# Mamba scan, mixture of experts, differential attention and expert-gated attention layers

A Trainium2 kernel in raw Bass, and a series of changes to it. Each change is traced through the code, then its result is given.

The kernel keeps four batches of 1024 tokens in `X` and runs four blocks over them: a Mamba scan, a top-two mixture of experts, a differential attention, and an attention whose projections and feed-forward are gated by experts. Python generators append `Step` objects to one list per engine, and `merge` interleaves two generators by a virtual clock that their `yield` values advance. Each step names the steps it must follow; a compute step that others follow raises its engine's semaphore, and each DMA raises the semaphore it was given by 16. Buffers are `Slot` objects, often in a `Ring`, whose `free` list holds the steps that the next writer must wait for. Between the phases, `barrier_tokens()` returns the last step of each compute queue, so that `WB`, `MA`, `BIG` and `HR` can be reused.

## The inputs

The reference program's inputs, by name, type and shape:

~~~text
L0_attn_x: float32 [4, 1024, 128]
L0_attn_W_in: float32 [512, 128]
L0_attn_conv_w: float32 [256, 1, 3]
L0_attn_conv_b: float32 [256]
L0_attn_W_xproj: float32 [40, 256]
L0_attn_W_dt: float32 [256, 8]
L0_attn_b_dt: float32 [256]
L0_attn_A_log: float32 [256, 16]
L0_attn_D: float32 [256]
L0_attn_W_out: float32 [128, 256]
L0_ffn_gate_w: float32 [8, 128]
L0_ffn_W1: float32 [8, 128, 512]
L0_ffn_b1: float32 [8, 512]
L0_ffn_W2: float32 [8, 512, 128]
L0_ffn_b2: float32 [8, 128]
L0_ffn_sW1: float32 [128, 512]
L0_ffn_sb1: float32 [512]
L0_ffn_sW2: float32 [512, 128]
L0_ffn_sb2: float32 [128]
L1_attn_Wq: float32 [128, 512]
L1_attn_Wkv: float32 [128, 1024]
L1_attn_Wout: float32 [512, 128]
L1_attn_lambda_q1: float32 [32]
L1_attn_lambda_k1: float32 [32]
L1_attn_lambda_q2: float32 [32]
L1_attn_lambda_k2: float32 [32]
L1_attn_gamma: float32 [64]
L1_ffn_ln1_w: float32 [128]
L1_ffn_ln1_b: float32 [128]
L1_ffn_ln2_w: float32 [128]
L1_ffn_ln2_b: float32 [128]
L1_ffn_smha_sim: float32 [128, 8]
L1_ffn_smha_gates: float32 [8]
L1_ffn_q_proj: float32 [8, 128, 128]
L1_ffn_k_proj: float32 [8, 128, 128]
L1_ffn_v_proj: float32 [8, 128, 128]
L1_ffn_o_proj: float32 [8, 128, 128]
L1_ffn_moe_sim: float32 [128, 8]
L1_ffn_moe_gates: float32 [8]
L1_ffn_w1: float32 [8, 128, 128]
L1_ffn_w2: float32 [8, 128, 128]
~~~

## The kernel

This version passes the check below. Parts that the changes do not touch are left out, as marked.

~~~python
import math
from contextlib import ExitStack
import numpy as np
import concourse.bass as bass
from concourse import mybir
F32 = mybir.dt.float32
F16 = mybir.dt.float16
BF16 = mybir.dt.bfloat16
U32 = mybir.dt.uint32
ALU = mybir.AluOpType
ACT = mybir.ActivationFunctionType
AX = mybir.AxisListType.X
NB, T, C = 4, 1024, 128
NT = T // 128
LAMBDA_INIT = 0.8 - 0.6 * math.exp(-0.3)
PARAMS = {
    "x": (NB * T, C), "winT": (128, 512), "convw": (128, 2, 3), "convb": (128, 2),
    "wx": (128, 2, 104), "wdt": (8, 256), "bdt": (128, 2), "alog": (128, 2, 16), "dcol": (128, 2),
    "woT": (128, 2, 128),
    "gwT": (128, 8), "w1": (128, 9, 512), "b1": (128, 9, 4), "w2": (128, 9, 4, 128), "b2": (9, 128),
    "wqk": (128, 1024), "wv": (128, 512), "wout": (128, 4, 128), "lam": (4, 32), "gam": (128, 1),
    "lnp": (4, 128), "sims": (128, 2, 8), "gates": (2, 8),
# ... lines 23 to 25 left out
class Step:
    def __init__(self, queue, emit, after, sem=None):
        self.queue, self.emit, self.after, self.sem = queue, emit, after, sem
        self.awaited, self.count = False, 0
class Slot:
    def __init__(self, ap):
        self.ap, self.free = ap, []
class Ring:
    def __init__(self, aps):
        self.slots, self.n = [Slot(a) for a in aps], 0
    def take(self):
        s = self.slots[self.n % len(self.slots)]
        self.n += 1
        return s
def flat(xs):
    out = []
    for x in xs:
        if isinstance(x, (list, tuple)):
            out += flat(x)
        elif x is not None:
            out.append(x)
    return out
def program(nc, d, out, phases="MFAD"):
    ctx = ExitStack()
    with ctx:
        def sb(name, shape, dt=F32):
            return ctx.enter_context(nc.sbuf_tensor(name, shape, dt))[tuple(slice(None) for _ in shape)]
        def sem(name):
            return ctx.enter_context(nc.semaphore(name))
        ps = [ctx.enter_context(nc.psum_tensor(f"ps{i}", [128, 1024], F32)) for i in range(4)]
        bank = [Slot(ps[i // 2][:, 512 * (i % 2):512 * (i % 2) + 512]) for i in range(8)]
        queues = {q: [] for q in ("pe", "act", "dve", "pool", "sp")}
        own = {q: sem("s_" + q) for q in queues}
        def add(q, emit, *after, sem=None):
            s = Step(q, emit, flat(after), sem)
            for a in s.after:
                a.awaited = True
            queues[q].append(s)
            return s
        def mm(o, l, r, st, sp, *after):
            return add("pe", lambda e: e.matmul(o, l, r, start=st, stop=sp), *after)
        def tr(o, i, idn, *after):
            return add("pe", lambda e: e.transpose(o, i, idn), *after)
        def act(o, i, f, *after, bias=0.0, scale=1.0, acc=None):
            if f == ACT.Copy:
                return add("act", lambda e: e.activation(o, i, f, scale=scale), *after)
            return add("act", lambda e: e.activation(o, i, f, bias=bias, scale=scale, accum_out=acc), *after)
        def tt(o, a, b, op, *after, q="dve"):
            return add(q, lambda e: e.tensor_tensor(o, a, b, op), *after)
        def ts(o, a, s1, s2, op0, op1, *after, q="dve"):
            if op1 is None:
                return add(q, lambda e: e.tensor_scalar(o, a, s1, None, op0), *after)
            return add(q, lambda e: e.tensor_scalar(o, a, s1, s2, op0, op1), *after)
        def stt(o, a, s, b, op0, op1, *after):
            return add("dve", lambda e: e.scalar_tensor_tensor(out=o, in0=a, scalar=s, in1=b, op0=op0, op1=op1),
                       *after)
        def cp(o, a, *after, q="dve"):
            return add(q, lambda e: e.tensor_copy(o, a), *after)
        def red(o, a, op, *after, negate=False):
            return add("dve", lambda e: e.tensor_reduce(o, a, AX, op, negate=negate), *after)
        def recip(o, a, *after):
            return add("dve", lambda e: e.reciprocal(o, a), *after)
        def dma(o, i, s, *after, q="sp"):
            return add(q, lambda e: e.dma_start(o, i), *after, sem=s)
        def fill(o, v, *after, q="dve"):
            return add(q, lambda e: e.memset(o, v), *after)
        X = sb("X", [128, 32, 128])
# ... lines 93 to 95 left out
        SEL = sb("sel", [128, 4096], BF16)
# ... lines 97 to 107 left out
        BIG = sb("BIG", [128, 9216])
        WB = sb("WB", [128, 9216])
        s_x = [sem(f"s_x{b}") for b in range(NB)]
        s_c = sem("s_c")
        consts = []
        def load(dst, name, view=None):
            consts.append(dma(dst, d[name] if view is None else view, s_c))
        xin = d["x"].rearrange("(n p) c -> p n c", p=128)
# ... lines 116 to 130 left out
        K = consts[-1]
# ... lines 132 to 136 left out
        st_ring = Ring([sb(f"st{i}", [128, 8, 10]) for i in range(4)])
        def layernorm(src, deps, dst, dst_free):
            n = len(src)
            s = st_ring.take()
            st, fr = s.ap, s.free
            a = [add("dve", (lambda j: lambda e: e.bn_stats(st[:, j, 0:6], src[j]))(j), deps[j], fr)
                 for j in range(n)]
            g = [add("dve", (lambda j: lambda e: e.bn_aggr(st[:, j, 6:8], st[:, j, 0:6]))(j), a[j])
                 for j in range(n)]
            e1 = ts(st[:, 0:n, 8:9], st[:, 0:n, 7:8], 1e-5, None, ALU.add, None, g[-1], q="pool")
            e2 = tt(st[:, 0:n, 9:10], st[:, 0:n, 8:9], half[:, 0, 0:n].rearrange("p (n o) -> p n o", o=1),
                    ALU.pow, e1, H0, q="pool")
            yield 3
            o = [ts(dst[j], src[j], st[:, j, 6:7], st[:, j, 9:10], ALU.subtract, ALU.mult, e2, dst_free)
                 for j in range(n)]
            s.free = [o[-1]]
            return o
        big = Ring([BIG[:, 1024 * i:1024 * i + 1024] for i in range(9)])
        ln_buf = Ring([sb(f"lnb{i}", [128, 8, 128]) for i in range(2)])
        xT_ring = Ring([sb(f"xT{i}", [128, 1024]) for i in range(2)])
        def transposes(src, deps, dstslot, banks, ev="act"):
            fr = dstslot.free
            toks = []
            n = len(src)
            for h in range((n + 3) // 4):
                bk = banks[h % len(banks)]
                m = min(4, n - 4 * h)
                t = [tr(bk.ap[:, 128 * j:128 * j + 128], src[4 * h + j], ident[:, :], deps[4 * h + j], K,
                        bk.free) for j in range(m)]
                o, i = dstslot.ap[:, 512 * h:512 * h + 128 * m], bk.ap[:, 0:128 * m]
                if ev == "act":
                    c = act(o, i, ACT.Copy, t[-1], fr)
                else:
                    c = cp(o, i, t[-1], fr)
                bk.free = [c]
                toks.append(c)
            return toks, t[-1]
        def tiles_of(b):
            return [X[:, 8 * b + j, :] for j in range(8)]
        def residual(src, deps, b, src_slots, q="dve"):
            s = ln_buf.take()
            o = yield from layernorm(src, deps, [s.ap[:, j, :] for j in range(8)], s.free)
            for sl in src_slots:
                sl.free = [o[-1]]
            r = tt(X[:, 8 * b:8 * b + 8, :], X[:, 8 * b:8 * b + 8, :], s.ap[:, :, :], ALU.add, o[-1], xtok[b], q=q)
            s.free = [r]
            xtok[b] = [r]
            return r
        MA = sb("MA", [128, 5 * 2048 + 2052])
# ... lines 186 to 188 left out
        BC = sb("bc", [128, 3072], BF16)
# ... lines 190 to 193 left out
        A_OK = ts(aneg[:, :], aneg[:, :], -1.0, None, ALU.mult, None, a1)
        S_OK = []
# ... lines 196 to 200 left out
        def mamba(b):
            B = bank[0:4]
# ... lines 203 to 299 left out
            def row(n, k):
                for h in range(2):
                    m = mm(ps[k][:, 512 * h:512 * h + 512], sel[:, 16 * k + n, :], bc[:, 0, 512 * h:512 * h + 512],
                           True, True, bcok, S_OK, B[2 * k].free, B[2 * k + 1].free)
                return m
            def decay(n):
                da = [big.take() for _ in range(2)]
                return da, [act(da[c].ap, dl[:, c, :], ACT.Exp, dd[c], da[c].free, A_OK,
                                scale=aneg[:, 16 * c + n:16 * c + n + 1]) for c in range(2)]
# ... lines 309 to 314 left out
                def scan(c):
                    o, a0 = db[c].ap, da[c].ap
                    return add("dve", lambda e: e.tensor_tensor_scan(o, a0, o, 0.0, ALU.mult, ALU.add),
                               ta[c], tb[c])
# ... lines 319 to 348 left out
            mfree["zs"] = [t[1]]
            deps = []
            for j in range(8):
                for c in range(2):
                    m = mm(ps[0][:, 128 * j:128 * j + 128], yy[:, c, 128 * j:128 * j + 128],
                           small["woT"][:, c, :], c == 0, c == 1, t[c], B[0].free, B[1].free)
                deps.append(m)
                if j % 2:
                    yield 0.9
            mfree["yy"] = [m]
            yield 2
            yield from residual([ps[0][:, 128 * j:128 * j + 128] for j in range(8)], [deps[3]] * 4 + [deps[7]] * 4, b, B[0:2])
            done.add(b)
            yield 8
        w1 = WB[:, 0:4608].rearrange("p (e f) -> p e f", e=9)
        w2 = WB[:, 4608:9216].rearrange("p (e f h) -> p e f h", e=9, f=4)
        HR = sb("HR", [128, 4096])
        OS = sb("OS", [128, 256])
        hr = Ring([HR[:, 512 * i:512 * i + 512] for i in range(8)])
        acc_r = Ring([sb(f"acc{i}", [128, 8, 128]) for i in range(1)])
        gbuf = Ring([sb(f"g{i}", [128, 8, 64]) for i in range(1)])
        gidx = Ring([sb(f"gi{i}", [128, 8, 8], U32) for i in range(2)])
        combT = sb("combT", [9, 1024])
        cfree = []
        def top2(lg, deps, out0, out1, mx, g8, free):
            gi = gidx.take()
            lt = []
            a = [add("dve", (lambda j: lambda e: e.max(mx[:, j, :], lg[:, j, :]))(j), deps, free)
                 for j in range(8)]
            lt = [add("dve", (lambda j: lambda e: e.max_index(gi.ap[:, j, :], mx[:, j, :], lg[:, j, :]))(j),
                      a[j], gi.free) for j in range(8)]
            f = cp(g8, gi.ap[:, :, :], lt)
            gi.free = [f]
            io = iota8[:, :].rearrange("p (o e) -> p o e", o=1).to_broadcast([128, 8, 8])
            r0 = tt(out0, io, g8[:, :, 0:1].to_broadcast([128, 8, 8]), ALU.is_equal, f, K)
            r1 = tt(out1, io, g8[:, :, 1:2].to_broadcast([128, 8, 8]), ALU.is_equal, f)
            return r0, r1, a
        UC = 1.1
        DC = 1.1
        def moe(b):
            MB, YB = bank[4:6], bank[6:8]
            while b not in done:
                yield 1
            s = ln_buf.take()
            o = yield from layernorm(tiles_of(b), [xtok[b]] * 8, [s.ap[:, j, :] for j in range(8)], s.free)
            yield 6
            xs = xT_ring.take()
            xt, last = transposes([s.ap[:, j, :] for j in range(8)], o, xs, MB)
            s.free = [last]
            yield 2
            bk = YB[0]
            for j in range(8):
                m = mm(bk.ap[:, 8 * j:8 * j + 8], xs.ap[:, 128 * j:128 * j + 128], small["gwT"][:, :], True, True,
                       xt, bk.free)
            gs = gbuf.take()
            g = gs.ap
            G = lambda i: g[:, :, 8 * i:8 * i + 8]
            lg = cp(G(0), bk.ap[:, 0:64].rearrange("p (j e) -> p j e", e=8), m, gs.free)
            bk.free = [lg]
            yield 2
            t0, t1, a = top2(G(0), lg, G(2), G(3), G(1), G(4), gs.free)
            r = tt(G(5)[:, :, 0:1], G(1)[:, :, 1:2], G(1)[:, :, 0:1], ALU.subtract, a)
            r = act(G(5)[:, :, 1:2], G(5)[:, :, 0:1], ACT.Exp, r)
            yield 3
            r1 = ts(G(5)[:, :, 2:3], G(5)[:, :, 1:2], 1.0, None, ALU.add, None, r)
            r2 = recip(G(5)[:, :, 3:4], G(5)[:, :, 2:3], r1)
            r3 = tt(G(5)[:, :, 4:5], G(5)[:, :, 3:4], G(5)[:, :, 1:2], ALU.mult, r2)
            c1 = tt(G(2), G(2), G(5)[:, :, 3:4].to_broadcast([128, 8, 8]), ALU.mult, r2, t0)
            c2 = tt(G(3), G(3), G(5)[:, :, 4:5].to_broadcast([128, 8, 8]), ALU.mult, r3, t1)
            c3 = tt(G(6), G(2), G(3), ALU.add, c1, c2)
            c4 = fill(G(7), 1.0, gs.free)
            comb = g[:, :, 48:57]
            for h in range(2):
                bk = YB[h]
                for j in range(4):
                    m = tr(bk.ap[0:9, 128 * j:128 * j + 128], comb[:, 4 * h + j, :], ident[:, :], c3, c4, bk.free)
                ct = act(combT[:, 512 * h:512 * h + 512], bk.ap[0:9, :], ACT.Copy, m, cfree)
                bk.free = [ct]
# ... lines 427 to 446 left out
            def combine(k):
                h, e = plan[k]
                bk, m = YB[k % 2], got[k]
                if e == 8:
                    t = act(ac.ap[:, 4 * h:4 * h + 4, :], bk.ap.rearrange("p (j c) -> p j c", c=128), ACT.Copy,
                            m, ac.free)
                    for j in range(4):
                        accs[4 * h + j] = t
                else:
                    for j in range(4):
                        J = 4 * h + j
                        t = accs[J] = stt(ac.ap[:, J, :], bk.ap[:, 128 * j:128 * j + 128],
                                          G(6)[:, J, e:e + 1], ac.ap[:, J, :], ALU.mult, ALU.add, m, accs[J], c3)
                bk.free = [t]
            hid, got = {}, {}
            for k, (h, e) in enumerate(plan + [(None, None)] * 2):
                if k < 18:
                    hid[k] = []
                    for f in range(4):
                        bk = MB[f % 2]
                        m = mm(bk.ap, w1[:, e, 128 * f:128 * f + 128], xs.ap[:, 512 * h:512 * h + 512], True, True,
                               xt[h], bk.free, W_F)
                        hb = hr.take()
                        t = act(hb.ap, bk.ap, ACT.Gelu, m, hb.free, bias=small["b1"][:, e, f:f + 1])
                        bk.free = [t]
                        hid[k].append((hb, t))
                        yield UC
                    xs.free = [m]
                if k > 1:
                    combine(k - 2)
                if 1 <= k <= 18:
                    yield from down(k - 1)
                yield DC
            md = got[17]
            cfree[:] = [md]
            yield from residual([ac.ap[:, j, :] for j in range(8)], accs, b, [ac])
            gs.free = [accs[-1]]
            yield 6
        WA = {}
        wqk = WB[:, 0:1024]
        wv = WB[:, 1024:1536]
        wout = WB[:, 1536:2048].rearrange("p (c n) -> p c n", c=4)
        lsc = sb("lsc", [128, 8])
        def attention_setup():
            j1 = tt(BIG[:, 0:32], lam[:, 0, :], lam[:, 1, :], ALU.mult, K, [s.free for s in big.slots])
            j2 = tt(BIG[:, 32:64], lam[:, 2, :], lam[:, 3, :], ALU.mult)
            r1 = red(lsc[:, 0:1], BIG[:, 0:32], ALU.add, j1)
            r2 = red(lsc[:, 1:2], BIG[:, 32:64], ALU.add, j2)
            x = act(lsc[:, 2:4], lsc[:, 0:2], ACT.Exp, r1, r2)
            y = tt(lsc[:, 4:5], lsc[:, 3:4], lsc[:, 2:3], ALU.subtract, x)
            z = ts(lsc[:, 5:6], lsc[:, 4:5], -LAMBDA_INIT, None, ALU.add, None, y)
            w = ts(wout, wout, small["gam"][:, 0:1], 1.0 - LAMBDA_INIT, ALU.mult, ALU.mult, WA["w"])
            WA["lam"], WA["wout"] = z, w
            WA["free"] = [r1, r2]
        def score_operands(b, g):
# ... lines 502 to 529 left out
            V = WA["V"].take()
# ... lines 531 to 581 left out
            def at(u, g):
                yield u
                for _ in g:
                    yield 0
# ... lines 586 to 599 left out
            def a0(i):
                sq = WA["sq"].take()
                q[i] = [sq, tt(sq.ap, o[:, i, :], o[:, i, :], ALU.mult, ot[i], sq.free, q="pool")]
            def a1(i):
                rb = WA["rb"].take()
                sq, t = q[i]
                t = red(rb.ap[:, 0, :], sq.ap.rearrange("p (h d) -> p h d", d=64), ALU.add, t, rb.free)
                sq.free = [t]
                t = ts(rb.ap[:, 1, :], rb.ap[:, 0, :], 1.0 / 64, None, ALU.mult, None, t, q="pool")
                t = tt(rb.ap[:, 2, :], rb.ap[:, 1, :], half[:, 1, 0:8], ALU.pow, t, H1, q="pool")
                t = ts(rb.ap[:, 3, :], rb.ap[:, 2, :], 1e-8, None, ALU.add, None, t, q="pool")
                q[i] = [rb, t]
            def a2(i):
                rb, t = q[i]
                t = recip(rb.ap[:, 4, :], rb.ap[:, 3, :], t)
                t = tt(o[:, i, :].rearrange("p (h d) -> p h d", d=64), o[:, i, :].rearrange("p (h d) -> p h d", d=64),
                       rb.ap[:, 4, :].rearrange("p (h o) -> p h o", o=1).to_broadcast([128, 8, 64]), ALU.mult, t)
                rb.free = [t]
                q[i] = t
            def a3(i):
                os = WA["oT"].take()
                bk = WA["ob"].take()
                for c in range(4):
                    x = tr(bk.ap[:, 128 * c:128 * c + 128], o[:, i, 128 * c:128 * c + 128], ident[:, :], q[i], bk.free)
                tk = act(os.ap, bk.ap, ACT.Copy, x, os.free)
                bk.free = [tk]
                q[i] = [os, tk, x]
            def a4(i):
                os, tk, x = q[i]
                bk = WA["ob"].take()
                for c in range(4):
                    m = mm(bk.ap[:, 0:128], os.ap[:, 128 * c:128 * c + 128], wout[:, c, :], c == 0, c == 3, tk,
                           WA["wout"], bk.free)
                os.free = [m]
                deps.append(act(y.ap[:, i, :], bk.ap[:, 0:128], ACT.Copy, m, y.free))
                bk.free = [deps[-1]]
                q[i] = x
# ... lines 637 to 656 left out
        def attention():
            units = [(b, g, i, pp) for b in range(NB) for g in range(4) for i in range(8) for pp in range(2)]
            per = 64
            O, ots, extra, rec = {}, {}, [], {}
            def scores(n, s_):
                b, g, i, pp = units[n]
                r = rec[n]
# ... lines 664 to 678 left out
            def sums(n):
                r, q = rec[n], rec[n - 1]
                L = r["L"].ap
                r["r"] = q["r"] = recip(L[:, 8:12], L[:, 4:8], r["e"], q["e"])
                c = tt(L[:, 12:14], L[:, 4:6], L[:, 10:12], ALU.mult, r["r"], q="pool")
                r["c"] = q["c"] = ts(L[:, 14:16], L[:, 12:14], lsc[:, 5:6], None, ALU.mult, None, c, WA["lam"],
                                     q="pool")
            def difference(n):
                r = rec[n]
                L, P, pp = r["L"].ap, r["P"], n % 2
                a, z, c = P[0].ap, P[1].ap, L[:, 14 + pp:15 + pp]
                x = ts(z[:, W:1024], z[:, W:1024], c, None, ALU.mult, None, r["c"], q="pool")
                x = tt(a[:, W:1024], a[:, W:1024], z[:, W:1024], ALU.add, x, q="pool")
                y = stt(a[:, 0:W], z[:, 0:W], c, a[:, 0:W], ALU.mult, ALU.add, r["c"])
                P[1].free = [x, y]
                r["D"] = [y] * (W // 128) + [x] * (8 - W // 128)
            def turn(n):
                r = rec[n]
                D = r["P"][0].ap
                dt_ = r["DT"] = WA["DT"].take()
                for k in range(8):
                    x = tr(ps[2][:, 128 * k:128 * k + 128], D[:, 128 * k:128 * k + 128], ident[:, :], r["D"][k],
                           bank[4].free, bank[5].free)
                e = act(dt_.ap, ps[2][:, :], ACT.Copy, x, dt_.free)
                bank[4].free = bank[5].free = [e]
                r["tk"] = e
                r["P"][0].free = [x]
            def weigh(n):
                b, g, i, pp = units[n]
                r = rec[n]
                V = r["V"]
                ob = bank[6]
                for k in range(8):
                    y = mm(ob.ap[64 * pp:64 * pp + 64, 0:128], V.ap[:, k, 64 * pp:64 * pp + 64],
                           r["DT"].ap[:, 128 * k:128 * k + 128], k == 0, k == 7, r["tk"], V.ready, ob.free)
                r["DT"].free = [y]
                r["y"] = y
                V.free = [y]
            def gather(n):
                os = WA["os"].take()
                e = act(os.ap, bank[6].ap[:, 0:128], ACT.Copy, rec[n]["y"], rec[n - 1]["y"], os.free)
                bank[6].free = [e]
                rec[n]["os"] = (os, e)
# ... lines 722 to 743 left out
            N = len(units)
            W, TL = 768, 4
# ... lines 746 to 748 left out
            def advance(n):
                nonlocal want
                if want is None or want > n:
                    return False
                want = next(prep, None)
                return True
            def tail(odd):
                if not extra:
                    return
                b, g, (i, ob) = extra[0]
                if settled[b] <= i and i or (ob and not odd):
                    return
                v = next(g, None)
                if v is None:
                    extra.pop(0)
                else:
                    extra[0][2] = v
            for n in range(N + 8):
# ... lines 767 to 780 left out
                if n < N:
                    scores(n, 1)
                if 0 <= n - 7 < N and n % 2 == 0:
                    settle(n - 7)
                if 0 <= n - TL - 1 < N:
                    weigh(n - TL - 1)
                if 0 <= n - 2 < N:
                    difference(n - 2)
                advance(n)
                tail(n % 2 == 1)
                if n % 64 < 8 or n % 64 > 52:
                    tail(n % 2 == 1)
            assert want is None
            WA["ob"].slots = [bank[i] for i in (7, 0, 1, 2, 3)]
            while extra:
                tail(True)
        wqkv3 = WB[:, 0:3072].rearrange("p (a e h) -> p a e h", a=3, e=8)
        wo3 = WB[:, 3072:4096].rearrange("p (e h) -> p e h", e=8)
        w13 = WB[:, 4096:5120].rearrange("p (e h) -> p e h", e=8)
        w23 = WB[:, 5120:6144].rearrange("p (e h) -> p e h", e=8)
        simn = sb("simn", [128, 2, 8])
        sgm = sb("sgm", [128, 2, 8])
        ones = sb("ones", [128, 128])
        WD = {}
        ones_t = fill(ones[:, :], 1.0)
        def experts_setup():
            sq = tt(lsq[:, 0:16], small["sims"][:, :, :].rearrange("p a e -> p (a e)"),
                    small["sims"][:, :, :].rearrange("p a e -> p (a e)"), ALU.mult, K)
            m = mm(bank[0].ap[:, 0:16], ones[:, :], lsq[:, 0:16], True, True, sq, ones_t, bank[0].free)
            a = act(lsq[:, 16:32], bank[0].ap[:, 0:16], ACT.Copy, m)
            bank[0].free = [a]
            p = tt(lsq[:, 32:48], lsq[:, 16:32], half[:, 1, 0:16], ALU.pow, a, H1, q="pool")
            q_ = ts(lsq[:, 48:64], lsq[:, 32:48], 1e-12, None, ALU.max, None, p)
            r = recip(lsq[:, 32:48], lsq[:, 48:64], q_)
            WD["sim"] = tt(simn[:, :, :].rearrange("p a e -> p (a e)"),
                           small["sims"][:, :, :].rearrange("p a e -> p (a e)"), lsq[:, 32:48], ALU.mult, r)
            e1 = act(sgm[:, :, :].rearrange("p a e -> p (a e)"), gts[:, :, :].rearrange("p a e -> p (a e)"), ACT.Exp,
                     K, scale=-1.0)
            e2 = ts(sgm[:, :, :], sgm[:, :, :], 1.0, None, ALU.add, None, e1)
            WD["sgm"] = recip(sgm[:, :, :], sgm[:, :, :], e2)
        lsq = sb("lsq", [128, 64])
        def affine_ln(src, deps, w, dst, free):
            o = yield from layernorm(src, deps, [dst[:, j, :] for j in range(8)], free)
            wb = lnp[:, w:w + 1, :].to_broadcast([128, 8, 128])
            bb = lnp[:, w + 1:w + 2, :].to_broadcast([128, 8, 128])
            t = tt(dst, dst, wb, ALU.mult, o, K)
            return tt(dst, dst, bb, ALU.add, t)
        def gating(n1, dep, n1T, dT, which, bk, gs, scratch):
            g = gs.ap
            G = lambda i: g[:, :, 8 * i:8 * i + 8]
# ... lines 831 to 844 left out
            bk.free = [l1]
            WD["logits"] = m
            l2 = tt(G(0), G(0), sgm[:, which:which + 1, :].to_broadcast([128, 8, 8]), ALU.subtract, l1, WD["sgm"])
            t0, t1, a = top2(G(0), l2, G(2), G(3), G(1), G(4), gs.free)
            oh = tt(G(2), G(2), G(3), ALU.add, t0, t1)
            ina = ts(G(7)[:, :, 4:5], G(1)[:, :, 0:1], 0.0, None, ALU.is_le, None, a)
            po = tt(G(2), G(2), G(7)[:, :, 4:5].to_broadcast([128, 8, 8]), ALU.mult, oh, ina)
            mk = ts(G(3), G(0), 0.0, None, ALU.is_gt, None, oh)
            mk = tt(G(3), G(3), G(2), ALU.add, mk, po)
            mx = ts(G(7)[:, :, 5:6], G(1)[:, :, 0:1], 0.0, None, ALU.max, None, a)
            e = ts(G(4), G(0), 0.0, None, ALU.max, None, t0, t1)
            e = tt(G(4), G(4), G(7)[:, :, 5:6].to_broadcast([128, 8, 8]), ALU.subtract, e, mx)
            e = act(G(5), G(4), ACT.Exp, e)
            yield 2
            e = tt(G(5), G(5), G(3), ALU.mult, e, mk)
            sm = red(G(7)[:, :, 6:7], G(5), ALU.add, e)
            sm = recip(G(7)[:, :, 7:8], G(7)[:, :, 6:7], sm)
            return G(6), tt(G(6), G(5), G(7)[:, :, 7:8].to_broadcast([128, 8, 8]), ALU.mult, sm)
        OFF = 20
        YQ = 0.9
        YA = 1.0
        YO = 0.9
        YM = 0.8
        def soft(b, k):
            R = WD["stream"][k]
            hs, n1, q1, k1, v1, xs, gs, L = (R[x] for x in ("hs", "n1", "q", "k", "v", "xT", "g", "L"))
            B, S0, S1 = bank[4 * k:4 * k + 4], ps[2 * k], ps[2 * k + 1]
            n1t = [n1.ap[:, j, :] for j in range(8)]
            hst = [hs.ap[:, j, :] for j in range(8)]
            o = yield from layernorm(tiles_of(b), [xtok[b]] * 8, hst, hs.free)
            yield 2
            t1 = yield from affine_ln(hst, o, 0, n1.ap, n1.free)
            yield 3
            xt, last = transposes(n1t, [t1] * 8, xs, B[0:2])
            yield 2
            rw, rt = yield from gating(n1.ap, t1, xs.ap, xt, 0, B[2], gs, big.take())
            xs.free = [WD["logits"]]
            yield 3
            for h in range(2):
                qb, kb, vb = B[0:3]
                def scaled(e):
                    sc = R["sc"].take()
                    ss = tt(sc.ap.rearrange("p (j c) -> p j c", c=128), n1.ap[:, 4 * h:4 * h + 4, :],
                            rw[:, 4 * h:4 * h + 4, e:e + 1].to_broadcast([128, 4, 128]), ALU.mult, rt, t1, sc.free,
                            q="pool")
                    sT = R["sT"].take()
                    tk, last = transposes([sc.ap[:, 128 * j:128 * j + 128] for j in range(4)], [ss] * 4, sT, [B[3]])
                    sc.free = [last]
                    return sT, tk
                nxt = scaled(0)
                yield 1
                for e in range(8):
                    sT, tk = nxt
                    if e < 7:
                        nxt = scaled(e + 1)
                    mm(qb.ap, wqkv3[:, 0, e, :], sT.ap, e == 0, e == 7, tk, WD["w"], qb.free)
                    yield YQ
                    mk_ = mm(kb.ap, wqkv3[:, 1, e, :], sT.ap, e == 0, e == 7, kb.free)
                    yield YQ
                    for j in range(4):
                        mv = add("pe", (lambda j, e, s_: lambda en: en.matmul(
                            vb.ap[:, 128 * j:128 * j + 128], s_.ap[:, 128 * j:128 * j + 128], wqkv3[:, 2, e, :],
                            start=(e == 0 and j == 0), stop=(e == 7), skip_group_check=True))(j, e, sT), vb.free)
                    sT.free = [mv]
                    yield 1.5 * YQ
                tq = act(q1.ap[:, 512 * h:512 * h + 512], qb.ap, ACT.Copy, mk_, q1.free, scale=128 ** -0.5)
                tk_ = act(k1.ap[:, 512 * h:512 * h + 512], kb.ap, ACT.Copy, mk_, k1.free)
                tv = act(v1.ap[:, 4 * h:4 * h + 4, :], vb.ap.rearrange("p (j c) -> p j c", c=128), ACT.Copy, mv,
                         v1.free)
                qb.free, kb.free, vb.free = [tq], [tk_], [tv]
            qk = [tq, tk_]
            lf = R["Lfree"]
            atk = []
            b0, b1 = B[0:2]
            def scores(i):
                w = 128 * (i + 1)
                for h in range((w + 511) // 512):
                    ww = min(512, w - 512 * h)
                    m = mm(S0[:, 512 * h:512 * h + ww], q1.ap[:, 128 * i:128 * i + 128],
                           k1.ap[:, 512 * h:512 * h + ww], True, True, qk, b0.free, b1.free)
                return m
            rl = {}
            def weighed(i):
                z = ts(n1.ap[:, i, :], B[3].ap[:, 0:128], L[:, 24 + i:25 + i], None, ALU.mult, None, y, rl[i])
                B[3].free = [z]
                atk.append(z)
            m = scores(0)
            for i in range(8):
# ... lines 933 to 936 left out
                t = act(pb.ap[:, 0:w], S0[:, 0:w], ACT.Exp, mx, pb.free, bias=L[:, i:i + 1],
                        acc=L[:, 16 + i:17 + i])
                b0.free = b1.free = [t]
                if i:
                    weighed(i - 1)
                yield 1.5 * YA
                if i < 7:
                    m = scores(i + 1)
                rl[i] = recip(L[:, 24 + i:25 + i], L[:, 16 + i:17 + i], t)
                pt = WD["PT"].take()
                tk, last = transposes([pb.ap[:, 128 * x:128 * x + 128] for x in range(i + 1)], [t] * (i + 1), pt,
                                      [B[2]])
                pb.free = [last]
                yield 1
                for x in range(i + 1):
                    y = mm(B[3].ap[:, 0:128], pt.ap[:, 128 * x:128 * x + 128], v1.ap[:, x, :], x == 0, x == i, tk, tv,
                           B[3].free)
                pt.free = [y]
                yield (1 + 0.2 * i) * YA
            weighed(7)
            q1.free = k1.free = [m]
            v1.free = [y]
            R["Lfree"] = [atk[-1]]
            xt, last = transposes(n1t, atk, xs, B[0:2])
            n1.free = [last]
            yield 1
            ht = [None] * 8
            om = {}
            for j in range(9):
                if j < 8:
                    pp = (S0, S1)[j % 2]
                    c0, c1 = B[2 * (j % 2):2 * (j % 2) + 2]
                    for h in range(2):
                        om[j] = mm(pp[:, 512 * h:512 * h + 512], xs.ap[:, 128 * j:128 * j + 128],
                                   wo3[:, 4 * h:4 * h + 4, :].rearrange("p e c -> p (e c)"), True, True, xt, c0.free,
                                   c1.free)
                        yield YO
                if j == 0:
                    continue
                j, m = j - 1, om[j - 1]
                pp = (S0, S1)[j % 2]
                c0, c1 = B[2 * (j % 2):2 * (j % 2) + 2]
                t = None
                for e in range(8):
                    t = stt(hs.ap[:, j, :], pp[:, 128 * e:128 * e + 128], rw[:, j, e:e + 1], hs.ap[:, j, :], ALU.mult,
                            ALU.add, m, t)
                c0.free = c1.free = [t]
                ht[j] = t
            xs.free = [m]
            gs.free = [t]
            t1 = yield from affine_ln(hst, ht, 2, n1.ap, n1.free)
            yield 3
            xt, last = transposes(n1t, [t1] * 8, xs, B[0:2])
            rw, rt = yield from gating(n1.ap, t1, xs.ap, xt, 1, B[2], gs, big.take())
            n1.free = [rt, last]
            yield 3
# ... lines 993 to 995 left out
            for k in range(18):
# ... lines 997 to 1005 left out
                if k > 1:
                    h, e = plan[k - 2]
                    bk = B[2 + k % 2]
                    for j in range(4):
                        J = 4 * h + j
# ... lines 1011 to 1028 left out
        def run(g):
            for _ in g:
                pass
        def chain(*gs):
            for g in gs:
                yield from g
        def merge(*streams):
            live = [[t0, i, g] for i, (t0, g) in enumerate(streams)]
            while live:
                s = min(live)
                c = next(s[2], None)
                if c is None:
                    live.remove(s)
                else:
                    s[0] += c
        W_F = None
        w_sem = sem("w_sem")
        if "F" in phases:
            dma(WB[:, 0:4608], d["w1"].rearrange("p e f -> p (e f)"), w_sem)
            W_F = dma(WB[:, 4608:9216], d["w2"].rearrange("p e f h -> p (e f h)"), w_sem)
        def barrier_tokens():
            return [q[-1] for k, q in queues.items() if k != "sp" and q]
        if "M" in phases and "F" in phases:
            merge((0, chain(*(mamba(b) for b in range(NB)))), (0, chain(*(moe(b) for b in range(NB)))))
        elif "M" in phases:
            run(chain(*(mamba(b) for b in range(NB))))
        elif "F" in phases:
            done.update(range(NB))
            run(chain(*(moe(b) for b in range(NB))))
        if "A" in phases:
            bt = barrier_tokens()
            w_sem2 = sem("w_sem2")
            dma(wqk, d["wqk"], w_sem2, bt)
            dma(wv, d["wv"], w_sem2)
            WA["w"] = dma(WB[:, 1536:2048], d["wout"].rearrange("p c n -> p (c n)"), w_sem2)
            WA["dsem"] = [[sem(f"dq{i}{j}") for j in range(2)] for i in range(2)]
            def sl(ap):
                s = Slot(ap)
                s.free = list(bt)
                return s
            def rg(aps):
                r = Ring([])
                r.slots = [sl(a) for a in aps]
                return r
# ... lines 1073 to 1080 left out
            WA["P"] = rg([WB[:, 6144 + 1024 * i:7168 + 1024 * i] for i in range(3)]
                         + [MA[:, 1024 * i:1024 * i + 1024] for i in range(3)]
                         + [SEL[:, 2048 * i:2048 * i + 2048].bitcast(F32) for i in range(2)]
                         + [WB[:, 5120:6144], BC[:, 0:2048].bitcast(F32)])
            WA["os"] = rg([OS[:, 128 * i:128 * i + 128] for i in range(2)])
            WA["DT"] = rg([MA[:, 3072 + 1024 * i:4096 + 1024 * i] for i in range(2)])
            WA["O"] = [sl(MA[:, 5120:9216].rearrange("p (i n) -> p i n", i=8)),
                       sl(HR[:, :].rearrange("p (i n) -> p i n", i=8))]
            WA["oT"] = rg([MA[:, 9216 + 512 * i:9728 + 512 * i] for i in range(2)])
            WA["sq"] = rg([MA[:, 10240 + 512 * i:10752 + 512 * i] for i in range(2)])
            WA["rb"] = rg([MA[:, 11264 + 40 * i:11304 + 40 * i].rearrange("p (a b) -> p a b", b=8) for i in range(3)])
            WA["l"] = rg([MA[:, 11904 + 16 * i:11920 + 16 * i] for i in range(8)])
            WA["ob"] = Ring([])
            WA["ob"].slots = [bank[7]]
            attention_setup()
            WA["stack"].slots[0].free += WA["free"]
            attention()
        if "D" in phases:
            bt = barrier_tokens()
            w_sem3 = sem("w_sem3")
            dma(WB[:, 0:3072], d["wqkv3"].rearrange("p a e h -> p (a e h)"), w_sem3, bt)
            dma(WB[:, 3072:4096], d["wo3"].rearrange("p e h -> p (e h)"), w_sem3)
            dma(WB[:, 4096:5120], d["w13"].rearrange("p e h -> p (e h)"), w_sem3)
            WD["w"] = dma(WB[:, 5120:6144], d["w23"].rearrange("p e h -> p (e h)"), w_sem3)
            def sl(ap):
                s = Slot(ap)
                s.free = list(bt)
                return s
            def rg(aps):
                r = Ring([])
                r.slots = [sl(a) for a in aps]
                return r
            for s in big.slots + hr.slots:
                s.free = s.free + list(bt)
            j8 = lambda ap: ap.rearrange("p (j c) -> p j c", c=128)
            big.slots = big.slots[0:2]
            at_ = lambda k: BIG[:, 1024 * k:1024 * k + 1024]
            WD["stream"] = []
            for k in range(2):
                m0 = 5120 * k
                r = {x: sl(MA[:, m0 + 1024 * i:m0 + 1024 * i + 1024]) for i, x in enumerate(("hs", "n1", "q", "k", "v"))}
                for x in ("hs", "n1", "v"):
                    r[x].ap = j8(r[x].ap)
                r["sc"] = rg([at_(2 + k)[:, 512 * i:512 * i + 512] for i in range(2)])
                r["sT"] = rg([at_(4 + k)[:, 512 * i:512 * i + 512] for i in range(2)])
                r["g"] = sl(at_(7)[:, 512 * k:512 * k + 512].rearrange("p (j n) -> p j n", j=8))
                r["L"] = at_(8)[:, 32 * k:32 * k + 32]
                r["Lfree"] = bt
                r["xT"] = xT_ring.slots[k]
                WD["stream"].append(r)
            WD["P"] = rg([WB[:, 6144:7168], WB[:, 7168:8192]])
            WD["PT"] = rg([WB[:, 8192:9216], at_(6)])
            experts_setup()
            s_o = sem("s_o")
            ov = out.rearrange("(n p) c -> p n c", p=128)
            outs = []
            merge((0, chain(soft(0, 0), soft(2, 0))), (OFF, chain(soft(1, 1), soft(3, 1))))
        else:
            s_o = sem("s_o")
            ov = out.rearrange("(n p) c -> p n c", p=128)
            outs = [dma(ov[:, 8 * b:8 * b + 8, :], X[:, 8 * b:8 * b + 8, :], s_o, xtok[b]) for b in range(NB)]
        sems = {}
        for q, steps in queues.items():
            n = 0
            for s in steps:
                if s.sem is not None:
                    sems[id(s.sem)] = s.count = sems.get(id(s.sem), 0) + 16
                elif s.awaited:
                    n += 1
                    s.count = n
        block = ctx.enter_context(nc.Block())
        def play(q, e):
            seen = {}
            for s in queues[q]:
# ... lines 1155 to 1164 left out
                if s.sem is not None:
                    ins.then_inc(s.sem, 16)
                elif s.awaited:
                    ins.then_inc(own[q], 1)
        @block.tensor
        def _(e):
            play("pe", e)
        @block.scalar
        def _(e):
            play("act", e)
        @block.vector
        def _(e):
            play("dve", e)
        @block.gpsimd
        def _(e):
            play("pool", e)
        @block.sync
        def _(e):
            play("sp", e)
            e.wait_ge(s_o, 16 * len(outs))
def layout(i):
    a = {k: np.asarray(v) for k, v in i.items()}
# ... lines 1187 to 1220 left out
def kernel(**inputs):
    import concourse.bacc as _bacc
    from concourse.bass_utils import run_bass_kernel_spmd as _run
    nc = _bacc.Bacc("TRN2", target_bir_lowering=False, num_devices=1)
    arrays = layout(inputs)
    d = {k: nc.dram_tensor(k + "_dram", v.shape, mybir.dt.from_np(v.dtype), kind="ExternalInput").ap()
         for k, v in arrays.items()}
    o = nc.dram_tensor("out_dram", (NB * T, C), F32, kind="ExternalOutput").ap()
    program(nc, d, o)
    r = _run(nc, [{k + "_dram": v for k, v in arrays.items()}], core_ids=[0])
    return r.results[0]["out_dram"].reshape(NB, T, C)
~~~

## The check

Each version is built for the chip and then run in the instruction-level simulator with its race detector on. The run must end, and the outputs must be finite and agree with the reference within bounds. A version can fail by a data race (a PSUM bank conflict among them), a semaphore race, a deadlock, NaN or inf, wrong values, a read of memory that it has not written, or a refusal by the build. The simulator fills memory that was never written with NaN and refuses most reads of bytes that still belong to an earlier tile.

## Change 1, to the kernel above

This one passes the check and is taken as given; a later change starts from it.

~~~diff
--- before.py
+++ after.py
@@ -171,6 +171,28 @@
                 bk.free = [c]
                 toks.append(c)
             return toks, t[-1]
+        def split(hi, lo, src, scale, deps, free):
+            t1 = act(hi, src, ACT.Copy, deps, free, scale=scale)
+            return t1, stt(lo, src, scale, hi, ALU.mult, ALU.subtract, t1)
+        def transposes_split(src, deps, dst, free, banks):
+            toks = []
+            n = len(src)
+            for h in range((n + 3) // 4):
+                bk = banks[h % len(banks)]
+                m = min(4, n - 4 * h)
+                t = [tr(bk.ap[:, 128 * j:128 * j + 128], src[4 * h + j], ident[:, :], deps[4 * h + j], K,
+                        bk.free) for j in range(m)]
+                c = slice(512 * h, 512 * h + 128 * m)
+                t1, t2 = split(dst[:, 0, c], dst[:, 1, c], bk.ap[:, 0:128 * m], XS, t[-1], free)
+                bk.free = [t2]
+                toks.append([t1, t2])
+            return toks, t[-1]
+        def product(o, w, x, st, sp, *after):
+            mm(o, w[0], x[0], st, False, *after)
+            mm(o, w[0], x[1], False, False, *after)
+            return mm(o, w[1], x[0], False, sp, *after)
+        XS, WS = 16.0, 256.0
+        BACK = 1.0 / (XS * WS)
         def tiles_of(b):
             return [X[:, 8 * b + j, :] for j in range(8)]
         def residual(src, deps, b, src_slots, q="dve"):
~~~

## Change 2, on top of change 1

~~~diff
--- before.py
+++ after.py
@@ -382,7 +382,8 @@
             yield from residual([ps[0][:, 128 * j:128 * j + 128] for j in range(8)], [deps[3]] * 4 + [deps[7]] * 4, b, B[0:2])
             done.add(b)
             yield 8
-        w1 = WB[:, 0:4608].rearrange("p (e f) -> p e f", e=9)
+        w1 = WB[:, 0:4608].bitcast(F16).rearrange("p (a e f) -> p a e f", a=2, e=9)
+        gw = sb("gw", [128, 2, 8], F16)
         w2 = WB[:, 4608:9216].rearrange("p (e f h) -> p e f h", e=9, f=4)
         HR = sb("HR", [128, 4096])
         OS = sb("OS", [128, 256])
@@ -415,17 +416,19 @@
             o = yield from layernorm(tiles_of(b), [xtok[b]] * 8, [s.ap[:, j, :] for j in range(8)], s.free)
             yield 6
             xs = xT_ring.take()
-            xt, last = transposes([s.ap[:, j, :] for j in range(8)], o, xs, MB)
+            xp = xs.ap.bitcast(F16).rearrange("p (a t) -> p a t", a=2)
+            xt, last = transposes_split([s.ap[:, j, :] for j in range(8)], o, xp, xs.free, MB)
             s.free = [last]
             yield 2
             bk = YB[0]
             for j in range(8):
-                m = mm(bk.ap[:, 8 * j:8 * j + 8], xs.ap[:, 128 * j:128 * j + 128], small["gwT"][:, :], True, True,
-                       xt, bk.free)
+                c = slice(128 * j, 128 * j + 128)
+                m = product(bk.ap[:, 8 * j:8 * j + 8], (xp[:, 0, c], xp[:, 1, c]), (gw[:, 0, :], gw[:, 1, :]), True,
+                            True, xt, WF, bk.free)
             gs = gbuf.take()
             g = gs.ap
             G = lambda i: g[:, :, 8 * i:8 * i + 8]
-            lg = cp(G(0), bk.ap[:, 0:64].rearrange("p (j e) -> p j e", e=8), m, gs.free)
+            lg = ts(G(0), bk.ap[:, 0:64].rearrange("p (j e) -> p j e", e=8), BACK, None, ALU.mult, None, m, gs.free)
             bk.free = [lg]
             yield 2
             t0, t1, a = top2(G(0), lg, G(2), G(3), G(1), G(4), gs.free)
@@ -486,10 +489,11 @@
                     hid[k] = []
                     for f in range(4):
                         bk = MB[f % 2]
-                        m = mm(bk.ap, w1[:, e, 128 * f:128 * f + 128], xs.ap[:, 512 * h:512 * h + 512], True, True,
-                               xt[h], bk.free, W_F)
+                        c, x = slice(128 * f, 128 * f + 128), slice(512 * h, 512 * h + 512)
+                        m = product(bk.ap, (w1[:, 0, e, c], w1[:, 1, e, c]), (xp[:, 0, x], xp[:, 1, x]), True, True,
+                                    xt[h], bk.free, WF, W_F)
                         hb = hr.take()
-                        t = act(hb.ap, bk.ap, ACT.Gelu, m, hb.free, bias=small["b1"][:, e, f:f + 1])
+                        t = act(hb.ap, bk.ap, ACT.Gelu, m, hb.free, bias=small["b1"][:, e, f:f + 1], scale=BACK)
                         bk.free = [t]
                         hid[k].append((hb, t))
                         yield UC
@@ -1064,10 +1068,18 @@
                 else:
                     s[0] += c
         W_F = None
-        w_sem = sem("w_sem")
+        w_sem, w2_sem = sem("w_sem"), sem("w2_sem")
         if "F" in phases:
-            dma(WB[:, 0:4608], d["w1"].rearrange("p e f -> p (e f)"), w_sem)
-            W_F = dma(WB[:, 4608:9216], d["w2"].rearrange("p e f h -> p (e f h)"), w_sem)
+            w1d = d["w1"].rearrange("p e f -> p (e f)")
+            dma(HR[:, :], w1d[:, 0:4096], w_sem)
+            last = dma(acc_r.slots[0].ap.rearrange("p j c -> p (j c)")[:, 0:512], w1d[:, 4096:4608], w_sem)
+            WF = []
+            for e in range(9):
+                src = hr.slots[e].ap if e < 8 else acc_r.slots[0].ap.rearrange("p j c -> p (j c)")[:, 0:512]
+                WF += split(w1[:, 0, e, :], w1[:, 1, e, :], src, WS, last, None)
+                (hr.slots[e] if e < 8 else acc_r.slots[0]).free = [WF[-1]]
+            WF += split(gw[:, 0, :], gw[:, 1, :], small["gwT"][:, :], WS, K, None)
+            W_F = dma(WB[:, 4608:9216], d["w2"].rearrange("p e f h -> p (e f h)"), w2_sem)
         def barrier_tokens():
             return [q[-1] for k, q in queues.items() if k != "sp" and q]
         if "M" in phases and "F" in phases:
~~~

The change stores `w1`, the gate weights and the tokens of `moe` as scaled fp16 pairs, multiplies them by `product`, and stages the raw `w1` in `HR` and the `acc_r` slot. Two things are to be checked: whether every later writer of the staging slots waits for the `split` steps that read them, and whether `BACK` undoes `XS` and `WS` wherever a product leaves PSUM.

Two loads raise `w_sem`, so `last` counts 32 and needs both; the `w2` load has `w2_sem` to itself. In `split`, ACT reads a raw slice and writes `hi`; the `stt` waits for `t1`, reads the same slice and writes `lo`. Each staging slot then gets `free = [WF[-1]]`, that `stt`, which ends after both reads. The eight `hr` slots cover all 4096 columns of `HR`, and the Gelu `act` waits on `hb.free`; the first `act` of `combine` waits on `ac.free`. `WA["O"]` takes `HR` only behind `barrier_tokens()`. No writer overtakes a `split`.

`product` sums hi·hi, hi·lo and lo·hi of operands scaled by 16 and 256, hence 4096 times the true value; the omitted lo·lo is near 2^-22 of it. `BACK` is 1/4096. `lg` multiplies by `BACK`. The Gelu `act` has `scale=BACK`, and the Trainium skill's page "ScalarE: Activation LUTs" gives `func(scale * in + bias)`, so `b1` is added unscaled. Both products list `WF`, so `gw` and `w1` are written when read.

Verdict: it passes the check.

Result: the version passed the check.

## Change 3, on top of change 2

~~~diff
--- before.py
+++ after.py
@@ -422,9 +422,8 @@
             yield 2
             bk = YB[0]
             for j in range(8):
-                c = slice(128 * j, 128 * j + 128)
-                m = product(bk.ap[:, 8 * j:8 * j + 8], (xp[:, 0, c], xp[:, 1, c]), (gw[:, 0, :], gw[:, 1, :]), True,
-                            True, xt, WF, bk.free)
+                m = mm(bk.ap[:, 8 * j:8 * j + 8], xs.ap[:, 128 * j:128 * j + 128], small["gwT"][:, :], True, True,
+                       xt, bk.free)
             gs = gbuf.take()
             g = gs.ap
             G = lambda i: g[:, :, 8 * i:8 * i + 8]
~~~

The change computes the gate logits of `moe` with one `mm` over `xs.ap` and `small["gwT"]` instead of `product` over the fp16 pairs. Two things are to be checked: whether the bytes of `xs.ap` read there are fp32 transposed tokens, and whether the factor `BACK` applied in `lg` matches the scale of what that `mm` leaves in `bk`.

`transposes_split` fills `xp`, the fp16 view of `xs.ap`. Its hi plane, 1024 fp16 values per partition, occupies fp32 columns 0 to 511, and its lo plane columns 512 to 1023. The `mm` reads `xs.ap[:, 128 * j:128 * j + 128]` as fp32. For j = 0 its 128 words hold the hi values of tokens 0 to 255, two per word, with the odd token's bits as sign and exponent. An entry 1.0 is stored as 16.0, fp16 bits 0x4C00; as the upper half of an fp32 word that reads as at least 2^25. From j = 4 on, the words are pairs of lo residues. The wait on `xt` is in place, so the read is ordered, but no column is a token.

`small["gwT"]` is the raw weight, without `WS`, and `lg` still multiplies by `BACK`, 1/4096. This second fault comes later, because the `mm` has already summed meaningless words. `top2` ranks those sums, `combine` weights the wrong experts, and `residual` adds the outcome to `X`, so the output is wrong.

Verdict: it gives wrong values.

Result: the version gave wrong values.

~~~text
output 0 (4, 1024, 128): relative error 4.783e-01 (under 2e-2 is asked for); farthest at (3, 480, 48): 5.040172576904297 for -2.4526920318603516
~~~

## Change 4, on top of change 2

~~~diff
--- before.py
+++ after.py
@@ -428,7 +428,7 @@
             gs = gbuf.take()
             g = gs.ap
             G = lambda i: g[:, :, 8 * i:8 * i + 8]
-            lg = ts(G(0), bk.ap[:, 0:64].rearrange("p (j e) -> p j e", e=8), BACK, None, ALU.mult, None, m, gs.free)
+            lg = cp(G(0), bk.ap[:, 0:64].rearrange("p (j e) -> p j e", e=8), m, gs.free)
             bk.free = [lg]
             yield 2
             t0, t1, a = top2(G(0), lg, G(2), G(3), G(1), G(4), gs.free)
~~~

The change evacuates the gate logits of `moe` from `bk` to `G(0)` with `cp` instead of a `ts` that multiplies by `BACK`. Two things are to be checked: whether the logits in `bk` are already at their true scale when `cp` reads them, and whether the `ACT.Exp` on `G(5)` receives the true difference of the top two logits.

The tokens reach `xp` through `split` with `XS`, 16, and the gate weights reach `gw` through `split` with `WS`, 256. `product` adds hi·hi, hi·lo and lo·hi of these scaled pairs, so `bk` holds 16 × 256 = 4096 times each logit. `cp` copies those numbers unchanged, and no other line between `bk` and `G(0)` applies `BACK`. The logits in `G(0)` are 4096 times too large.

The order that `max` and `max_index` find is unaffected by a positive factor, so `top2` still names the right two experts. `G(5)[:, :, 0:1]` then holds second minus first, also 4096 times too large, and goes straight into `ACT.Exp`. For a true gap of 0.5 the exponential should be 0.607 and the weights 0.622 and 0.378. Here it is exp(-2048), which is 0, and the weights become 1 and 0. The argument is never positive, so nothing overflows.

`G(6)` therefore keeps one expert for each token whose gap is not tiny. `combine` multiplies the second expert by nearly nothing, and `residual` adds that wrong mixture to `X`.

Verdict: it gives wrong values.

Result: the version gave wrong values.

~~~text
output 0 (4, 1024, 128): relative error 3.104e-01 (under 2e-2 is asked for); farthest at (3, 135, 12): 2.852172374725342 for -1.6892695426940918
~~~

## Change 5, on top of change 2

~~~diff
--- before.py
+++ after.py
@@ -820,7 +820,7 @@
             WA["ob"].slots = [bank[i] for i in (7, 0, 1, 2, 3)]
             while extra:
                 tail(True)
-        wqkv3 = WB[:, 0:3072].rearrange("p (a e h) -> p a e h", a=3, e=8)
+        wqkv3 = WB[:, 0:3072].bitcast(F16).rearrange("p (k a e h) -> p k a e h", k=2, a=3, e=8)
         wo3 = WB[:, 3072:4096].rearrange("p (e h) -> p e h", e=8)
         w13 = WB[:, 4096:5120].rearrange("p (e h) -> p e h", e=8)
         w23 = WB[:, 5120:6144].rearrange("p (e h) -> p e h", e=8)
@@ -914,29 +914,36 @@
                             rw[:, 4 * h:4 * h + 4, e:e + 1].to_broadcast([128, 4, 128]), ALU.mult, rt, t1, sc.free,
                             q="pool")
                     sT = R["sT"].take()
-                    tk, last = transposes([sc.ap[:, 128 * j:128 * j + 128] for j in range(4)], [ss] * 4, sT, [B[3]])
+                    p = sT.ap.bitcast(F16).rearrange("p (a t) -> p a t", a=2)
+                    tk, last = transposes_split([sc.ap[:, 128 * j:128 * j + 128] for j in range(4)], [ss] * 4, p,
+                                                sT.free, [B[3]])
                     sc.free = [last]
-                    return sT, tk
+                    return sT, p, tk
                 nxt = scaled(0)
                 yield 1
                 for e in range(8):
-                    sT, tk = nxt
+                    sT, p, tk = nxt
+                    x = (p[:, 0, :], p[:, 1, :])
+                    w = lambda a: (wqkv3[:, 0, a, e, :], wqkv3[:, 1, a, e, :])
                     if e < 7:
                         nxt = scaled(e + 1)
-                    mm(qb.ap, wqkv3[:, 0, e, :], sT.ap, e == 0, e == 7, tk, WD["w"], qb.free)
+                    product(qb.ap, w(0), x, e == 0, e == 7, tk, WD["wqkv"], qb.free)
                     yield YQ
-                    mk_ = mm(kb.ap, wqkv3[:, 1, e, :], sT.ap, e == 0, e == 7, kb.free)
+                    mk_ = product(kb.ap, w(1), x, e == 0, e == 7, kb.free)
                     yield YQ
                     for j in range(4):
-                        mv = add("pe", (lambda j, e, s_: lambda en: en.matmul(
-                            vb.ap[:, 128 * j:128 * j + 128], s_.ap[:, 128 * j:128 * j + 128], wqkv3[:, 2, e, :],
-                            start=(e == 0 and j == 0), stop=(e == 7), skip_group_check=True))(j, e, sT), vb.free)
+                        for q_, (k_, l_) in enumerate(((0, 0), (0, 1), (1, 0))):
+                            mv = add("pe", (lambda o, s_, w_, st, sp: lambda en: en.matmul(
+                                o, s_, w_, start=st, stop=sp, skip_group_check=True))(
+                                vb.ap[:, 128 * j:128 * j + 128], p[:, k_, 128 * j:128 * j + 128],
+                                wqkv3[:, l_, 2, e, :], (e, j, q_) == (0, 0, 0), (e, q_) == (7, 2)), vb.free)
                     sT.free = [mv]
                     yield 1.5 * YQ
-                tq = act(q1.ap[:, 512 * h:512 * h + 512], qb.ap, ACT.Copy, mk_, q1.free, scale=128 ** -0.5)
-                tk_ = act(k1.ap[:, 512 * h:512 * h + 512], kb.ap, ACT.Copy, mk_, k1.free)
+                tq = act(q1.ap[:, 512 * h:512 * h + 512], qb.ap, ACT.Copy, mk_, q1.free,
+                         scale=128 ** -0.5 * BACK)
+                tk_ = act(k1.ap[:, 512 * h:512 * h + 512], kb.ap, ACT.Copy, mk_, k1.free, scale=BACK)
                 tv = act(v1.ap[:, 4 * h:4 * h + 4, :], vb.ap.rearrange("p (j c) -> p j c", c=128), ACT.Copy, mv,
-                         v1.free)
+                         v1.free, scale=BACK)
                 qb.free, kb.free, vb.free = [tq], [tk_], [tv]
             qk = [tq, tk_]
             lf = R["Lfree"]
@@ -994,7 +1001,7 @@
                     c0, c1 = B[2 * (j % 2):2 * (j % 2) + 2]
                     for h in range(2):
                         om[j] = mm(pp[:, 512 * h:512 * h + 512], xs.ap[:, 128 * j:128 * j + 128],
-                                   wo3[:, 4 * h:4 * h + 4, :].rearrange("p e c -> p (e c)"), True, True, xt, c0.free,
+                                   wo3[:, 4 * h:4 * h + 4, :].rearrange("p e c -> p (e c)"), True, True, xt, WD["w"], c0.free,
                                    c1.free)
                         yield YO
                 if j == 0:
@@ -1132,9 +1139,16 @@
         if "D" in phases:
             bt = barrier_tokens()
             w_sem3 = sem("w_sem3")
-            dma(WB[:, 0:3072], d["wqkv3"].rearrange("p a e h -> p (a e h)"), w_sem3, bt)
+            wq_sem = sem("wq_sem")
+            raw = WB[:, 6144:9216]
+            lw = dma(raw, d["wqkv3"].rearrange("p a e h -> p (a e h)"), wq_sem, bt)
             dma(WB[:, 3072:4096], d["wo3"].rearrange("p e h -> p (e h)"), w_sem3)
             dma(WB[:, 4096:5120], d["w13"].rearrange("p e h -> p (e h)"), w_sem3)
+            WD["wqkv"] = []
+            for a in range(3):
+                k = slice(1024 * a, 1024 * a + 1024)
+                WD["wqkv"] += split(*(wqkv3[:, y, a, :, :].rearrange("p e h -> p (e h)") for y in range(2)), raw[:, k],
+                                    WS, lw, None)
             WD["w"] = dma(WB[:, 5120:6144], d["w23"].rearrange("p e h -> p (e h)"), w_sem3)
             def sl(ap):
                 s = Slot(ap)
@@ -1164,6 +1178,8 @@
                 WD["stream"].append(r)
             WD["P"] = rg([WB[:, 6144:7168], WB[:, 7168:8192]])
             WD["PT"] = rg([WB[:, 8192:9216], at_(6)])
+            for x in WD["P"].slots + WD["PT"].slots:
+                x.free = x.free + WD["wqkv"]
             experts_setup()
             s_o = sem("s_o")
             ov = out.rearrange("(n p) c -> p n c", p=128)
~~~

The change turns the `wqkv3` products of `soft` into fp16 pairs, staging the raw weights in `WB[:, 6144:9216]` and splitting them into `WB[:, 0:3072]`. Two things are to be checked: whether the `WD["P"]` and `WD["PT"]` slots are written only after the `split` steps have read `raw`, and whether every reader of `wo3`, `w13` and `w23` runs behind a wait on `WD["w"]`.

`raw` is `WB[:, 6144:9216]`; its load waits on `bt` and is alone on `wq_sem`. Three `split` calls read 1024 columns each, ACT after `lw` and the `stt` after its `t1`, and all six steps enter `WD["wqkv"]`. The two `WD["P"]` slots and `WB[:, 8192:9216]` in `WD["PT"]` cover the same columns. `x.free = x.free + WD["wqkv"]` puts the six steps into each slot; the Exp `act` lists `pb.free`, and `transposes` passes `dstslot.free` to its copy. The first overwrite follows every read. The pairs, 2 × 3 × 8 × 128 = 6144 fp16 values, fill `WB[:, 0:3072]`, clear of `raw`.

`w_sem3` now counts three loads, and `WD["w"]`, the third, stands at 48, reached only when `wo3`, `w13` and `w23` have all landed. The `om` matmuls, which read `wo3`, list it. What `soft` adds after them, the `for k in range(18)` part included, stands later in the one `pe` list. The Trainium skill's page "TensorE: Matmul & The Clock Gate" has matmuls start and complete in program order, and the transposes in between wait through `ht` for `om`, so `w13` and `w23` matmuls come behind that wait. `tq`, `tk_` and `tv` each apply `BACK`.

Verdict: it passes the check.

Result: the version passed the check.
